# A change to a kernel

A Trainium2 kernel in raw Bass for eight cores. Each change is traced through the code before it is run; then its result is given, and at the end why.

## The inputs

From the reference program:

~~~python
kernel_name = 'mk_seq_preln_d1_jaxref_2048_8f7751'
def setup_inputs(seed: int = 0):
    np.random.seed(seed)
    _w = jnp.asarray
    def _L0_attn_setup():
        import jax, jax.numpy as jnp
        import numpy as np
        D_MODEL = 2048
        N_HEADS = 16
        HEAD_DIM = D_MODEL // N_HEADS
        LN_EPS = 1e-06
        NEG_INF = float('-inf')
        def _layernorm_scale_only(x, scale):
            mean = jnp.mean(x, axis=-1, keepdims=True)
            var = jnp.var(x, axis=-1, keepdims=True)
            return (x - mean) * jax.lax.rsqrt(var + LN_EPS) * scale
        key = jax.random.key(seed)
        ks = jax.random.split(key, 4)
        B, S = (2, 2048)
        x = jax.random.normal(ks[0], (B, S, D_MODEL), dtype=jnp.float32)
        Wqkv = jax.random.normal(ks[1], (D_MODEL, 3 * D_MODEL), dtype=jnp.float32) * 0.02
        q_ln_scale = jnp.ones((D_MODEL,), dtype=jnp.float32)
        k_ln_scale = jnp.ones((D_MODEL,), dtype=jnp.float32)
        out_W = jax.random.normal(ks[2], (D_MODEL, D_MODEL), dtype=jnp.float32) * 0.02
        return {'x': x, 'Wqkv': Wqkv, 'q_ln_scale': q_ln_scale, 'k_ln_scale': k_ln_scale, 'out_W': out_W}
    _L0_attn_in = _L0_attn_setup()
    def _L0_ffn_setup():
        import jax, jax.numpy as jnp
        import numpy as np
        DIM = 2048
        HID = 5632
        ZERO_POINT = 128.0
        def _qlinear(x, wq, scale):
            W = (wq.astype(jnp.float32) - ZERO_POINT) * scale[:, None]
            return jnp.einsum('bsd,hd->bsh', x, W)
        key = jax.random.key(seed)
        ks = jax.random.split(key, 7)
        B, S = (4, 2048)
        sg = jax.random.uniform(ks[1], (HID,)) * (0.02 / np.sqrt(DIM)) + 0.0001
        su = jax.random.uniform(ks[3], (HID,)) * (0.02 / np.sqrt(DIM)) + 0.0001
        sd = jax.random.uniform(ks[5], (DIM,)) * (0.02 / np.sqrt(HID)) + 0.0001
        return {'x': jax.random.normal(ks[0], (B, S, DIM), dtype=jnp.float32), 'wq_gate': jax.random.randint(ks[2], (HID, DIM), 0, 256, dtype=jnp.int32), 's_gate': sg, 'wq_up': jax.random.randint(ks[4], (HID, DIM), 0, 256, dtype=jnp.int32), 's_up': su, 'wq_down': jax.random.randint(ks[6], (DIM, HID), 0, 256, dtype=jnp.int32), 's_down': sd}
    _L0_ffn_in = _L0_ffn_setup()
    _d = {
        "L0_attn_x": _L0_attn_in["x"],
        "L0_attn_Wqkv": _L0_attn_in["Wqkv"],
        "L0_attn_q_ln_scale": _L0_attn_in["q_ln_scale"],
        "L0_attn_k_ln_scale": _L0_attn_in["k_ln_scale"],
        "L0_attn_out_W": _L0_attn_in["out_W"],
        "L0_ffn_wq_gate": _L0_ffn_in["wq_gate"],
        "L0_ffn_s_gate": _L0_ffn_in["s_gate"],
        "L0_ffn_wq_up": _L0_ffn_in["wq_up"],
        "L0_ffn_s_up": _L0_ffn_in["s_up"],
        "L0_ffn_wq_down": _L0_ffn_in["wq_down"],
        "L0_ffn_s_down": _L0_ffn_in["s_down"],
    }
    _x0 = _d["L0_attn_x"]
    _d["L0_attn_x"] = jax.random.normal(jax.random.fold_in(jax.random.key(seed), 1), (16, 2048, 2048), dtype=_x0.dtype)
    del _x0
    return _d
~~~

## The kernel

This version passes the check below. Parts that the changes do not touch are left out, as marked.

~~~python
import numpy as np
from contextlib import ExitStack
import concourse.bass as bass
import concourse.mybir as mybir
from concourse.bass_utils import run_bass_kernel_spmd
F32 = mybir.dt.float32
BF16 = mybir.dt.bfloat16
I32 = mybir.dt.int32
I8 = mybir.dt.int8
AF = mybir.ActivationFunctionType
ALU = mybir.AluOpType
AX = mybir.AxisListType
NCORES = 8
B, S, D = 16, 2048, 2048
BL = B // NCORES
T = BL * S
NT = T // 128
HID = 5632
NHC = HID // 128
NH = 16
E3 = 3 * D
EPS1 = 1e-5
# ... lines 23 to 29 stand in the diff
        self.ap = ap
    def at(self, off_b, shape, dtype):
        n = DT_SIZE[dtype]
        for x in shape[1:]:
            n *= x
        assert off_b % 64 == 0 and off_b + n <= ARENA_B, (off_b, n)
        v = self.ap[:, off_b:off_b + n].bitcast(dtype)
        if len(shape) == 2:
            return v
        if len(shape) == 3:
            return v.rearrange("p (a b) -> p a b", a=shape[1])
        raise ValueError(shape)
class Chain:
    def __init__(self, e, sem):
        self.e, self.sem, self.n, self.seen = e, sem, 0, 0
    def done(self, ins):
        self.n += 1
        ins.then_inc(self.sem, 1)
        return self.n
# ... lines 49 to 53 left out
STEPS = []
# ... lines 55 to 65 left out
GSTEP = 128
LAG = 5
NSLOT = GSTEP + LAG + 2
def interleave(grp):
    slots = NSLOT if grp < 3 else 0
    t = 0
    for j in range(4 * NHC):
        while t < slots and t * 150 < 2 * 150 + j * NSLOT:
# ... lines 74 to 79 stand in the diff
    nc = bass.Bass("TRN2", target_bir_lowering=False)
    X = nc.dram_tensor("k_x", [BL, S, D], F32, kind="ExternalInput").ap()
    WQKV = nc.dram_tensor("k_wqkv", [D, E3], F32, kind="ExternalInput").ap()
    QG = nc.dram_tensor("k_qg", [128, 16], F32, kind="ExternalInput").ap()
    KG = nc.dram_tensor("k_kg", [128, 16], F32, kind="ExternalInput").ap()
    WO = nc.dram_tensor("k_wo", [D, D], F32, kind="ExternalInput").ap()
    WG = nc.dram_tensor("k_wg", [NHC, 128, D], I32, kind="ExternalInput").ap()
    SG = nc.dram_tensor("k_sg", [128, NHC], F32, kind="ExternalInput").ap()
    WU = nc.dram_tensor("k_wu", [NHC, 128, D], I32, kind="ExternalInput").ap()
# ... lines 89 to 93 left out
    scr_qT = nc.dram_tensor("k_scr_qt", [BL, 16, 128, S], BF16, kind="Internal").ap()
    scr_kT = nc.dram_tensor("k_scr_kt", [BL, 16, 128, S], BF16, kind="Internal").ap()
    scr_v = nc.dram_tensor("k_scr_v", [BL, NH, 128, 16, 128], BF16, kind="Internal").ap()
    scr_cT = nc.dram_tensor("k_scr_ct", [BL, 16, 128, S], BF16, kind="Internal").ap()
    scr_xp = nc.dram_tensor("k_scr_xp", [T, D], F32, kind="Internal").ap()
    scr_wo = nc.dram_tensor("k_scr_wo", [128, 16, D], BF16, kind="Internal").ap()
    scr_wg = nc.dram_tensor("k_scr_wg", [NHC, 128, D], BF16, kind="Internal").ap()
    scr_wu = nc.dram_tensor("k_scr_wu", [NHC, 128, D], BF16, kind="Internal").ap()
    scr_tT = nc.dram_tensor("k_scr_tt", [NHC, 128, T], BF16, kind="Internal").ap()
    with ExitStack() as ctx:
        ident_bf = ctx.enter_context(nc.sbuf_tensor("k_identb", [128, 128], BF16))
        cmask = ctx.enter_context(nc.sbuf_tensor("k_cmask", [128, 128], BF16))
        vecs = ctx.enter_context(nc.sbuf_tensor("k_vecs", [128, 240], F32))
        smalls = ctx.enter_context(nc.sbuf_tensor("k_smalls", [128, 64], F32))
        stats = ctx.enter_context(nc.sbuf_tensor("k_stats", [128, 128], F32))
        arena_t = ctx.enter_context(nc.sbuf_tensor("k_arena", [128, ARENA_B], I8))
        psA_t = ctx.enter_context(nc.psum_tensor("k_psA", [128, 2048], F32))
        psB_t = ctx.enter_context(nc.psum_tensor("k_psB", [128, 2048], F32))
        A = Arena(arena_t[:, :])
        psA = psA_t[:, :]
        psB = psB_t[:, :]
        psAB = [psA, psB]
        qg_sb = vecs[:, 0:16]
        kg_sb = vecs[:, 16:32]
        g_sb = vecs[:, 32:48]
# ... lines 119 to 122 left out
        pmax = [smalls[:, 16 + i:17 + i] for i in range(4)]
        negmax = [smalls[:, 20 + i:21 + i] for i in range(4)]
# ... lines 125 to 128 left out
        one = smalls[:, 38:39]
        xst = [stats[:, 0:24], stats[:, 24:48]]
        qst = [stats[:, 48:72], stats[:, 72:96]]
        xmv = [stats[:, 96:98], stats[:, 98:100]]
# ... lines 133 to 135 left out
        xrs = [stats[:, 108:109], stats[:, 109:110]]
        qrs = [stats[:, 110:111], stats[:, 111:112]]
        qnm = [stats[:, 112:113], stats[:, 113:114]]
        def sem(name):
            return ctx.enter_context(nc.semaphore("s_" + name))
        s_dve = sem("dve")
        s_const, s_vld, s_vcp = sem("const"), sem("vld"), sem("vcp")
        s_xld, s_ht, s_hst = ([sem(n + "%d" % i) for i in range(3)] for n in ("xld", "ht", "hst"))
# ... lines 144 to 151 stand in the diff
        s_qg, s_sc, s_neg, s_ex, s_rz, s_pn, s_cx, s_cev = (
            sem(n) for n in ("qg", "sc", "neg", "ex", "rz", "pn", "cx", "cev"))
        s_wo32, s_wo, s_wost = sem("wo32"), sem("wo"), sem("wost")
        s_cld, s_x2ld, s_xpst, s_h2t = (
            [sem(n + "0"), sem(n + "1")] for n in ("cld", "x2ld", "xpst", "h2t"))
        s_omm, s_xp, s_ovar, s_osq, s_oh = (sem(n) for n in ("omm", "xp", "ovar", "osq", "oh"))
# ... lines 158 to 163 stand in the diff
        s_ddq, s_dmm, s_dev = sem("ddq"), sem("dmm"), sem("dev")
        wr_sb = [A.at(68 * KB, [128, 16, 2048], BF16), A.at(4 * KB, [128, 16, 2048], BF16)]
        hT_t = [A.at(o * KB, [128, 16, 128], BF16) for o in (132, 136, 140)]
        xa = [A.at(o * KB, [128, D], F32) for o in (144, 152, 160)]
        h_bf = [A.at(168 * KB, [128, D], BF16), A.at(172 * KB, [128, D], BF16)]
        tp_ps = [t.bitcast(BF16).rearrange("p (c t) -> p c t", c=16)
                 for t in (psB[:, 0:1024], psB[:, 1024:2048], psA[:, 0:1024])]
        q_bf = [A.at(176 * KB, [128, D], BF16), A.at(180 * KB, [128, D], BF16)]
# ... lines 172 to 196 stand in the diff
        tT_t = [A.at(106 * KB, [128, NHC, 512], BF16), A.at(0, [128, NHC, 512], BF16)]
        xp_t = [A.at(194 * KB, [128, 512], F32), A.at(196 * KB, [128, 512], F32)]
        y_t = [A.at(198 * KB, [128, 512], F32), A.at(200 * KB, [128, 512], F32)]
# ... lines 200 to 226 stand in the diff
            e.wait_ge(s_cst[0], 256 * (grp + 1))
            e.wait_ge(s_cst[1], 256 * (grp + 1))
        def wait_proj_done(e, grp):
            e.wait_ge(s_omm, 32 * (grp + 1))
# ... lines 231 to 253 left out
        def sync_program(e):
# ... lines 255 to 268 left out
            def qk_transpose(n):
                e.wait_ge(s_qn, n + 1)
                if n >= 2:
                    e.wait_ge(s_qst[n % 2], 16 * (n // 2))
                e.dma_start_transpose(out=qkT_stage[n % 2], in_=q_bf[n % 2]).then_inc(s_qt[n % 2], 16)
            for i in range(3):
                x_load(i)
# ... lines 276 to 310 stand in the diff
                    e.wait_ge(s_xpst[i % 2], 16 * (i // 2))
                e.dma_start(out=xpa[i // 8][i % 2], in_=X[s, t0:t0 + 128, :]).then_inc(s_x2ld[i % 2], 16)
            def h2_transpose(i):
# ... lines 314 to 323 stand in the diff
                proj_loads(8 * grp + 1)
                if grp:
                    e.wait_ge(s_wost, 16)
                    for p in range(4):
                        e.wait_ge(s_gu, 88 * grp - 12 + 3 * p)
# ... lines 329 to 335 stand in the diff
                    if i % 8 < 6:
                        proj_loads(i + 2)
# ... lines 338 to 365 left out
        def gpsimd_program(e):
# ... lines 367 to 400 left out
            def dequantise(u):
                e.wait_ge(s_ild[u % 2], 16 * (u // 2 + 1))
                if u >= 2:
                    e.wait_ge(s_ist[u % 2], 16 * (u // 2))
                e.tensor_scalar(out=gu_bf[u % 2], in0=gu_i32[u % 2], scalar1=-128.0, scalar2=one,
# ... lines 406 to 430 stand in the diff
                e.wait_ge(s_ex, PIECES_TO[k])
# ... lines 432 to 438 stand in the diff
                    q_gamma(NH * grp)
                if t % 8 == 6 and t < GSTEP - 8:
# ... lines 441 to 446 stand in the diff
                e.wait_ge(s_mu, 2 * n + 2)
# ... lines 448 to 459 stand in the diff
                    e.wait_ge(s_xp, 4 * i + 4)
                    e.dma_start(out=scr_xp[s * S + t0:s * S + t0 + 128, :], in_=xpa[grp][i % 2]
                                ).then_inc(s_xpst[i % 2], 16)
                for kind, j in interleave(grp):
                    if kind == "slot":
                        slot(grp + 1, j)
                        continue
# ... lines 467 to 472 stand in the diff
                e.wait_ge(s_dev, m + 1)
                e.dma_start(out=Y[i // 16, (i % 16) * 128:(i % 16 + 1) * 128, q * 512:(q + 1) * 512],
                            in_=y_t[m % 2]).then_inc(s_y[m % 2], 16)
        def tensor_program(e):
            e.wait_ge(s_const, 2)
            def qkv_tile(n, d):
# ... lines 479 to 485 left out
                for es in range(4):
                    ins = e.matmul(psAB[n % 2][:, es * 512:(es + 1) * 512], hT_t[n % 3][:, d, :],
# ... lines 488 to 490 left out
            for i in range(3):
                e.wait_ge(s_xh, i + 1)
                for d in range(16):
                    ins = e.transpose(tp_ps[i][:, d, :], h_bf[i % 2][:, d * 128:(d + 1) * 128], ident_bf[:, :])
                ins.then_inc(s_tp, 1)
            e.wait_ge(s_h0, 3)
# ... lines 497 to 525 stand in the diff
                ins.then_inc(s_sc, 1)
            def context(hi):
                s, qt, h, sub, k_len, p0 = STEPS[4 * hi + 3]
                hd = hi // 2
                for i in range(4):
                    e.wait_ge(s_pt[i], 16 * (hi + 1))
                e.wait_ge(s_vvld[h % 3], 16 * head_uses(hd))
                if hi >= 2:
                    e.wait_ge(s_cev, hi - 1)
# ... lines 535 to 542 stand in the diff
                if t < GSTEP:
                    scores(k, 0)
                if t >= LAG + 3 and (t - LAG) % 4 == 3 and t - LAG < GSTEP:
                    context((k - LAG) // 4)
                if t < GSTEP and STEPS[k][4] > 1024:
                    scores(k, 1)
            def proj(i, es):
                grp, w = i // 8, 4 * i + es
                if es == 0:
# ... lines 552 to 559 stand in the diff
                        e.wait_ge(s_mu, 88 * grp)
# ... lines 561 to 567 stand in the diff
                c, hf, up = j // 4, j % 4 // 2, j % 2
                n = NHC * grp + c
                if c == 0 and not up:
                    e.wait_ge(s_h2t[0], 16 * (4 * grp + 2 * hf + 2))
# ... lines 572 to 588 stand in the diff
                        proj(i, es)
                for kind, j in interleave(grp):
                    if kind == "slot":
# ... lines 592 to 609 left out
        def vector_program(e):
# ... lines 611 to 661 left out
            def row_max(k, pn):
                s, qt, h, sub, k_len, p0 = STEPS[k]
# ... lines 664 to 674 stand in the diff
                if k >= 4:
                    e.wait_ge(s_ex, PIECES_TO[k - 4])
                e.tensor_tensor(out=negmax[k % 4], in0=pmax[(k % 2) * 2], in1=pmax[(k % 2) * 2 + 1], op=ALU.min
                                ).then_inc(s_neg, 1)
            def row_sum(k):
                s, qt, h, sub, k_len, p0 = STEPS[k]
# ... lines 681 to 687 left out
            def slot(grp, t):
                k = GSTEP * grp + t
                if t < GSTEP:
                    at = row_max(k, 0)
                    if STEPS[k][4] > 1024:
                        join_max(k, row_max(k, 1))
                if 1 <= t <= GSTEP:
                    row_sum(k - 1)
            def proj_norm(i):
# ... lines 697 to 707 left out
                e.bn_aggr(out=xmv[b], in_=xst[b]).then_inc(s_ovar, 1)
                e.wait_ge(s_osq, i + 1)
# ... lines 710 to 716 stand in the diff
                n = NHC * grp + c
                if not up:
                    e.wait_ge(s_th, 2 * n + hf + 1)
                    e.scalar_tensor_tensor(out=sig_sb[hf], in0=sig_sb[hf], scalar=1.0, in1=gm_ps[0],
                                           op0=ALU.add, op1=ALU.mult).then_inc(s_ga, 1)
# ... lines 722 to 764 left out
        def scalar_program(e):
            e.wait_ge(s_const, 2)
            def x_root(i):
                e.wait_ge(s_xvar, i + 1)
# ... lines 769 to 780 stand in the diff
                e.dma_start(out=gu_i32[u % 2], in_=(WU if u % 2 else WG)[u // 2]).then_inc(s_ild[u % 2], 16)
            def h_copy(i):
                e.wait_ge(s_tp, i + 1)
                e.activation(out=hT_t[i], in_=tp_ps[i], func=AF.Identity).then_inc(s_h0, 1)
# ... lines 785 to 790 left out
            for n in range(2 * NT):
# ... lines 792 to 797 left out
                q_room(n)
                e.activation(out=q_bf[n % 2], in_=psAB[n % 2], func=AF.Identity, bias=qnm[n % 2], scale=qrs[n % 2]
# ... lines 800 to 836 stand in the diff
                e.wait_ge(s_neg, k + 1)
# ... lines 838 to 844 stand in the diff
                n, at = divmod(t - LAG, 4)
                if n >= 1 and at == 0:
                    context_evacuate(32 * grp + n - 1)
                if n >= 1 and at == 1:
                    context_store(32 * grp + n - 1)
                    if n % 2 == 0 and n // 2 + 2 < NH:
                        head_loads(NH * grp + n // 2 + 2)
                if grp and t == 3:
                    head_loads(NH * grp + 1)
                if grp and t == 5:
                    head_loads(NH * grp + 2)
                if t < GSTEP:
                    exponentials(GSTEP * grp + t)
# ... lines 858 to 889 stand in the diff
                    e.wait_ge(s_ovar, i + 1)
# ... lines 891 to 907 stand in the diff
                        continue
# ... lines 909 to 918 stand in the diff
        block.tensor(tensor_program)
        block.vector(vector_program)
# ... lines 921 to 958 left out
~~~

## The check

Each version is built for the chip and then run in the instruction-level simulator with its race detector on. The run must end, and the outputs must be finite and agree with the reference within bounds. A version can fail by a data race, a semaphore race, a deadlock, NaN or inf, wrong values, a read of memory that it has not written, or a refusal by the build. The simulator fills memory that was never written with NaN and refuses most reads of bytes that still belong to an earlier tile.

## Change 1, to the kernel above

~~~diff
--- before.py
+++ after.py
@@ -23,7 +23,7 @@
 EPS2 = 1e-6
 ISQ = float(1.0 / np.sqrt(128.0))
 KB = 1024
-ARENA_B = 204 * KB
+ARENA_B = 206 * KB
 DT_SIZE = {F32: 4, BF16: 2, I32: 4, I8: 1}
 class Arena:
     def __init__(self, ap):
@@ -74,6 +74,16 @@
             yield "slot", t
             t += 1
         yield "chunk", j
+V0 = 40
+def v_order():
+    t = 0
+    for c in range(4 * NT):
+        while t < NSLOT and t * 84 < (c - V0) * NSLOT:
+            yield "slot", t
+            t += 1
+        yield "chunk", c
+KU, VU = 28, 28
+SPLIT = (KU + VU) // 2
 def pieces_of(k_len):
     return [(k0, min(1024, k_len - k0)) for k0 in range(0, k_len, 1024)]
 def build_nc():
@@ -144,8 +154,10 @@
         s_xvar, s_xsq, s_xh = sem("xvar"), sem("xsq"), sem("xh")
         s_tp, s_h0 = sem("tp"), sem("h0")
         s_w = [[sem("w%s%d" % (n, i)) for i in range(4)] for n in ("q", "k", "v")]
-        s_qt, s_qst, s_vst = ([sem(n + "0"), sem(n + "1")] for n in ("qt", "qst", "vst"))
+        s_qt, s_qst = ([sem(n + "0"), sem(n + "1")] for n in ("qt", "qst"))
         s_mm, s_qvar, s_qsq, s_qr, s_qn = (sem(n) for n in ("mm", "qvar", "qsq", "qr", "qn"))
+        s_vst = [sem("vst%d" % i) for i in range(4)]
+        s_vmm, s_vev = sem("vmm"), sem("vev")
         s_qkld, s_vvld = ([sem(n + "%d" % i) for i in range(3)] for n in ("qkld", "vvld"))
         s_pt = [sem("pt%d" % i) for i in range(4)]
         s_cst = [sem("cst0"), sem("cst1")]
@@ -158,6 +170,8 @@
         s_ild, s_ist, s_gbl, s_ubl, s_tst = (
             [sem(n + "0"), sem(n + "1")] for n in ("ild", "ist", "gbl", "ubl", "tst"))
         s_idq, s_g, s_gu, s_th, s_ga, s_mu = (sem(n) for n in ("idq", "g", "gu", "th", "ga", "mu"))
+        s_gld, s_uld, s_gst, s_ust = ([sem(n + "0"), sem(n + "1")] for n in ("gld", "uld", "gst", "ust"))
+        s_gdq, s_udq = sem("gdq"), sem("udq")
         s_sdb = sem("sdb")
         s_tld = [[sem("tld%d%d" % (b, p)) for p in range(4)] for b in range(2)]
         s_dld, s_xpld, s_y = ([sem(n + "0"), sem(n + "1")] for n in ("dld", "xpld", "y"))
@@ -172,25 +186,38 @@
         qkT_stage = [A.at(184 * KB, [128, 16, 128], BF16), A.at(188 * KB, [128, 16, 128], BF16)]
         gu_i32 = [A.at(144 * KB, [128, 2048], I32), A.at(152 * KB, [128, 2048], I32)]
         gu_bf = [A.at(160 * KB, [128, 2048], BF16), A.at(164 * KB, [128, 2048], BF16)]
-        h2T_sb = A.at(0, [128, 16, 1024], BF16)
-        kT_h = [A.at(o * KB, [128, S], BF16) for o in (32, 36, 40)]
-        vT_h = [A.at(o * KB, [128, 16, 128], BF16) for o in (44, 48, 52)]
-        qT_h = [A.at(o * KB, [128, 1024], BF16) for o in (56, 58, 60)]
-        p_bf = [A.at(o * KB, [128, S], BF16) for o in (62, 66, 70)]
-        psc_bf = [A.at(o * KB, [128, S], BF16) for o in (74, 78, 82, 86)]
-        pT_sb = [A.at(o * KB, [128, 16, 512], BF16) for o in (90, 106)]
-        cT_h = [A.at(122 * KB, [128, 512], BF16), A.at(123 * KB, [128, 512], BF16)]
-        sc_ps = [psA[:, 0:1024], psA[:, 1024:2048], psB[:, 1024:2048]]
+        half_i32 = [A.at(144 * KB, [128, 1024], I32), A.at(148 * KB, [128, 1024], I32)]
+        half_bf = [A.at(152 * KB, [128, 1024], BF16), A.at(154 * KB, [128, 1024], BF16)]
+        v_stage = [A.at(o * KB, [128, 512], BF16) for o in (176, 177, 178, 179)]
+        h2T_sb = [A.at((68 if g == 0 else 0) * KB, [128, 16, 1024], BF16) for g in range(4)]
+        at_k = [(172, 174, 180), (132, 134, 136), (32, 36, 40), (32, 36, 40)]
+        at_v = [(182, 184, 186), (138, 140, 142), (44, 48, 52), (44, 48, 52)]
+        at_q = [(188, 190, 192), (144, 146, 148), (56, 58, 60), (56, 58, 60)]
+        at_p = [(194, 196, 198), (150, 152, 154), (62, 66, 70), (62, 66, 70)]
+        at_s = [(200, 202, 0, 2), (156, 158, 160, 162), (74, 78, 82, 86), (74, 78, 82, 86)]
+        at_t = [(156, 164), (100, 108), (90, 106), (90, 106)]
+        at_c = [(204, 205), (116, 117), (122, 123), (122, 123)]
+        kmax = [1024, 1024, 2048, 2048]
+        kT_h = [[A.at(o * KB, [128, kmax[g]], BF16) for o in at_k[g]] for g in range(4)]
+        vT_h = [[A.at(o * KB, [128, kmax[g] // 128, 128], BF16) for o in at_v[g]] for g in range(4)]
+        qT_h = [[A.at(o * KB, [128, 1024], BF16) for o in at_q[g]] for g in range(4)]
+        p_bf = [[A.at(o * KB, [128, kmax[g]], BF16) for o in at_p[g]] for g in range(4)]
+        psc_bf = [[A.at(o * KB, [128, kmax[g]], BF16) for o in at_s[g]] for g in range(4)]
+        pT_sb = [[A.at(o * KB, [128, kmax[g] // 128, 512], BF16) for o in at_t[g]] for g in range(4)]
+        cT_h = [[A.at(o * KB, [128, 512], BF16) for o in at_c[g]] for g in range(4)]
+        sc_ps = [psA[:, 0:1024], psA[:, 1024:2048]]
         ctx_ps = [psB[:, 0:512], psB[:, 512:1024]]
         gm_ps = [psB[:, 1024:1536], psB[:, 1536:2048]]
-        wo_sb = [A.at((126 if g == 0 else 62) * KB, [128, 16, D], BF16) for g in range(4)]
-        xpa = [[A.at((o + (90 if g == 0 else 126)) * KB, [128, D], F32) for o in (0, 8)] for g in range(4)]
-        cT_t = [A.at(36 * KB, [128, 16, 128], BF16), A.at(40 * KB, [128, 16, 128], BF16)]
-        h2_bf = [A.at(48 * KB, [128, D], BF16), A.at(52 * KB, [128, D], BF16)]
-        wg_bf = [A.at(190 * KB, [128, 2048], BF16), A.at(174 * KB, [128, 2048], BF16)]
-        wu_bf = [A.at(194 * KB, [128, 2048], BF16), A.at(178 * KB, [128, 2048], BF16)]
-        sig_sb = [A.at(182 * KB, [128, 512], F32), A.at(184 * KB, [128, 512], F32)]
-        tT_sb = [A.at(198 * KB, [128, 1024], BF16), A.at(200 * KB, [128, 1024], BF16)]
+        wo_sb = [A.at(o * KB, [128, 16, D], BF16) for o in (4, 100, 62, 62)]
+        xpa = [[A.at((o + b) * KB, [128, D], F32) for b in (0, 8)] for o in (164, 164, 126, 126)]
+        cT_t = [[A.at((o + b) * KB, [128, 16, 128], BF16) for b in (0, 4)] for o in (116, 36, 36, 36)]
+        h2_bf = [[A.at((o + b) * KB, [128, D], BF16) for b in (0, 4)] for o in (124, 48, 48, 48)]
+        wg_i32 = [A.at(0, [128, 2048], I32), A.at(8 * KB, [128, 2048], I32)]
+        wu_i32 = [A.at(16 * KB, [128, 2048], I32), A.at(24 * KB, [128, 2048], I32)]
+        wg_bf = [A.at(180 * KB, [128, 2048], BF16), A.at(184 * KB, [128, 2048], BF16)]
+        wu_bf = [A.at(188 * KB, [128, 2048], BF16), A.at(192 * KB, [128, 2048], BF16)]
+        sig_sb = [A.at(196 * KB, [128, 512], F32), A.at(198 * KB, [128, 512], F32)]
+        tT_sb = [A.at(200 * KB, [128, 1024], BF16), A.at(202 * KB, [128, 1024], BF16)]
         sd_b = A.at(44 * KB, [128, D], F32)
         wd_i32 = [A.at(52 * KB, [128, 2, 512], I32), A.at(56 * KB, [128, 2, 512], I32)]
         wd_bf = [A.at(62 * KB, [128, NHC, 512], BF16), A.at(150 * KB, [128, NHC, 512], BF16)]
@@ -200,27 +227,25 @@
         def tokens(i):
             s, g = GROUPS[i // 8]
             return s, g * 1024 + i % 8 * 128
-        def score_buffer(p):
-            return p % 3 if p < GSTEP else (p - GSTEP) % 2
+        def v_bank(c):
+            return psA[:, c * 512:(c + 1) * 512] if c < 4 else gm_ps[c % 2]
         def head_uses(hd):
             grp, h = divmod(hd, NH)
             return grp * (6 if h % 3 == 0 else 5) + h // 3 + 1
-        def dequant_turns(n):
-            def upto(m):
-                return max(0, 4 * (m - 8) // 3) if m <= NT else 32 + 7 * (m - NT) // 4
-            return range(upto(n - NT), upto(n - NT + 1)) if n >= NT else range(0)
+        def dequant_turns(m):
+            def upto(x):
+                return max(0, (x - 8) * KU // (NT - 8))
+            return range(upto(m), upto(m + 1))
+        def gate_loads(n):
+            return n // 2 + 1 - (0 if n < NHC else (NHC - SPLIT) // 2)
         def h_wait(e, n):
             if n < 3:
                 e.wait_ge(s_h0, n + 1)
             else:
                 e.wait_ge(s_ht[n % 3], 16 * (n // 3))
-        def wait_qkv_done(e):
-            e.wait_ge(s_mm, 3 * NT)
-            e.wait_ge(s_qn, 3 * NT)
-            e.wait_ge(s_qst[0], 16 * NT)
-            e.wait_ge(s_qst[1], 16 * NT)
-            e.wait_ge(s_vst[0], 16 * (NT // 2))
-            e.wait_ge(s_vst[1], 16 * (NT // 2))
+        def wait_k_done(e):
+            e.wait_ge(s_mm, 2 * NT)
+            e.wait_ge(s_qn, 2 * NT)
         def wait_attention_done(e, grp):
             e.wait_ge(s_cx, 32 * (grp + 1))
             e.wait_ge(s_pn, GSTEP * (grp + 1))
@@ -276,35 +301,37 @@
             x_load(3)
             def h_load(n):
                 i = n % NT
-                e.wait_ge(s_mm, n - 2)
+                if n - 3 < 2 * NT:
+                    e.wait_ge(s_mm, n - 2)
+                else:
+                    e.wait_ge(s_vmm, 4 * (n - 2 - 2 * NT))
                 e.wait_ge(s_hst[i % 3], 16 * (i // 3 + 1))
                 if n < NT + 3:
                     e.wait_ge(s_hst[n % 3], 16 * ((n - 3) // 3 + 1))
                 e.dma_start(out=hT_t[n % 3], in_=scr_hT[i].rearrange("p (c t) -> p c t", c=16)
                             ).then_inc(s_ht[n % 3], 16)
-            for n in range(3 * NT - 2):
+            for n in range(2 * NT):
                 if n + 4 < NT:
                     x_load(n + 4)
                 if 3 <= n + 2 < NT:
                     h_transpose(n + 2)
                 elif n:
                     h_load(n + 2)
-                if n < 2 * NT:
-                    qk_transpose(n)
-            wait_qkv_done(e)
+                qk_transpose(n)
             def p_transpose(k):
                 s, qt, h, sub, k_len, p0 = STEPS[k]
                 hi = k // 4
                 e.wait_ge(s_pn, k + 1)
                 if hi >= 2 and sub == 0:
                     e.wait_ge(s_cx, hi - 1)
-                e.dma_start_transpose(out=pT_sb[hi % 2][:, 0:k_len // 128, sub * 128:(sub + 1) * 128],
-                                      in_=psc_bf[k % 4][:, 0:k_len]).then_inc(s_pt[k % 4], 16)
+                grp = k // GSTEP
+                e.dma_start_transpose(out=pT_sb[grp][hi % 2][:, 0:k_len // 128, sub * 128:(sub + 1) * 128],
+                                      in_=psc_bf[grp][k % 4][:, 0:k_len]).then_inc(s_pt[k % 4], 16)
             def proj_loads(i):
                 s, t0 = tokens(i)
                 if i >= 2:
                     e.wait_ge(s_omm, 4 * (i - 1))
-                e.dma_start(out=cT_t[i % 2], in_=scr_cT[s, :, :, t0:t0 + 128].rearrange("c p t -> p c t")
+                e.dma_start(out=cT_t[i // 8][i % 2], in_=scr_cT[s, :, :, t0:t0 + 128].rearrange("c p t -> p c t")
                             ).then_inc(s_cld[i % 2], 16)
                 if i >= 2:
                     e.wait_ge(s_oh, i - 1)
@@ -314,10 +341,15 @@
                 e.wait_ge(s_oh, i + 1)
                 if i % 8 == 0:
                     e.wait_ge(s_gu, 88 * (i // 8))
-                e.dma_start_transpose(out=h2T_sb[:, :, i % 8 * 128:(i % 8 + 1) * 128], in_=h2_bf[i % 2]
+                e.dma_start_transpose(out=h2T_sb[i // 8][:, :, i % 8 * 128:(i % 8 + 1) * 128], in_=h2_bf[i // 8][i % 2]
                                       ).then_inc(s_h2t[i % 2], 16)
-            for k in range(GSTEP):
-                p_transpose(k)
+            for kind, j in v_order():
+                if kind == "slot":
+                    if j < GSTEP:
+                        p_transpose(j)
+                elif j % 4 == 0 and j // 4 + 2 < NT:
+                    h_load(2 * NT + j // 4 + 2)
+            e.wait_ge(s_vmm, 4 * NT)
             for grp in range(4):
                 wait_attention_done(e, grp)
                 proj_loads(8 * grp)
@@ -329,7 +361,7 @@
                         e.dma_start(out=wo_sb[grp][:, 4 * p:4 * p + 4, :], in_=scr_wo[:, 4 * p:4 * p + 4, :]
                                     ).then_inc(s_wo, 16)
                 if grp == 0:
-                    e.wait_ge(s_wo32, 16)
+                    e.wait_ge(s_wo32, 64)
                     e.dma_start(out=scr_wo, in_=wo_sb[0]).then_inc(s_wost, 16)
                 for i in range(8 * grp, 8 * grp + 8):
                     h2_transpose(i)
@@ -406,25 +438,35 @@
                                 op0=ALU.add, op1=ALU.mult).then_inc(s_idq, 1)
                 e.wait_ge(s_idq, u + 1)
                 e.dma_start(out=(scr_wu if u % 2 else scr_wg)[u // 2], in_=gu_bf[u % 2]).then_inc(s_ist[u % 2], 16)
+            def half_dequantise(v):
+                u, x = KU + v // 2, v % 2
+                e.wait_ge(s_ild[x], 16 * (KU // 2 + v // 2 + 1))
+                e.wait_ge(s_ist[0], 16 * (KU // 2 + (v // 2 if x == 0 else 0)))
+                e.wait_ge(s_ist[1], 16 * (KU // 2 + (v // 2 if x else 0)))
+                e.tensor_scalar(out=half_bf[x], in0=half_i32[x], scalar1=-128.0, scalar2=one,
+                                op0=ALU.add, op1=ALU.mult).then_inc(s_idq, 1)
+                e.wait_ge(s_idq, KU + v + 1)
+                e.dma_start(out=(scr_wu if u % 2 else scr_wg)[u // 2, :, x * 1024:(x + 1) * 1024], in_=half_bf[x]
+                            ).then_inc(s_ist[x], 16)
+            def v_store(c):
+                i, es = divmod(c, 4)
+                s, blk = divmod(i, 16)
+                e.wait_ge(s_vev, c + 1)
+                e.dma_start(out=scr_v[s, 4 * es:4 * es + 4, :, blk, :].rearrange("h t d -> t h d"),
+                            in_=v_stage[c % 4].rearrange("p (h d) -> p h d", h=4)).then_inc(s_vst[c % 4], 16)
             for n in range(NT, 2 * NT):
                 qk_store(n)
                 if n % 3 == 0 and n // 3 < 19:
                     qkv_weights(2, 0, n // 3 - 11)
-                for u in dequant_turns(n - 1):
+                for u in dequant_turns(n - NT - 1):
                     dequantise(u)
-            for i in range(NT):
-                s, blk = divmod(i, 16)
-                for u in dequant_turns(2 * NT + i - 1):
-                    dequantise(u)
-                e.wait_ge(s_qn, 2 * NT + i + 1)
-                e.dma_start(out=scr_v[s, :, :, blk, :].rearrange("h t d -> t h d"),
-                            in_=q_bf[i % 2].rearrange("p (h d) -> p h d", h=NH)).then_inc(s_vst[i % 2], 16)
-            for u in dequant_turns(3 * NT - 1):
+            for u in dequant_turns(NT - 1):
                 dequantise(u)
             def q_gamma(hd):
                 h = hd % 16
+                grp = hd // NH
                 e.wait_ge(s_qkld[h % 3], 32 * head_uses(hd))
-                e.tensor_scalar(out=qT_h[h % 3], in0=qT_h[h % 3], scalar1=1.0, scalar2=g_sb[:, h:h + 1],
+                e.tensor_scalar(out=qT_h[grp][h % 3], in0=qT_h[grp][h % 3], scalar1=1.0, scalar2=g_sb[:, h:h + 1],
                                 op0=ALU.mult, op1=ALU.mult).then_inc(s_qg, 1)
             def p_scale(k):
                 k_len = STEPS[k][4]
@@ -432,7 +474,8 @@
                 e.wait_ge(s_rz, k + 1)
                 if k >= 4:
                     e.wait_ge(s_pt[k % 4], 16 * (k // 4))
-                e.tensor_scalar(out=psc_bf[k % 4][:, 0:k_len], in0=p_bf[k % 3][:, 0:k_len], scalar1=1.0,
+                grp = k // GSTEP
+                e.tensor_scalar(out=psc_bf[grp][k % 4][:, 0:k_len], in0=p_bf[grp][k % 3][:, 0:k_len], scalar1=1.0,
                                 scalar2=rz[k % 4], op0=ALU.mult, op1=ALU.mult).then_inc(s_pn, 1)
             def slot(grp, t):
                 if t == 0:
@@ -441,6 +484,28 @@
                     q_gamma(NH * grp + t // 8 + 1)
                 if 1 <= t <= GSTEP:
                     p_scale(GSTEP * grp + t - 1)
+            def gate_dequantise(n):
+                m = n - SPLIT
+                e.wait_ge(s_gld[n % 2], 16 * (m // 2 + 1))
+                e.wait_ge(s_g, 2 * n - 2)
+                if m >= 2:
+                    e.wait_ge(s_gst[n % 2], 16 * (m // 2))
+                e.tensor_scalar(out=wg_bf[n % 2], in0=wg_i32[n % 2], scalar1=-128.0, scalar2=one,
+                                op0=ALU.add, op1=ALU.mult).then_inc(s_gdq, 1)
+            def up_dequantise(n):
+                m = n - SPLIT
+                e.wait_ge(s_uld[n % 2], 16 * (m // 2 + 1))
+                e.wait_ge(s_gu, 2 * n - 2)
+                if m >= 2:
+                    e.wait_ge(s_ust[n % 2], 16 * (m // 2))
+                e.tensor_scalar(out=wu_bf[n % 2], in0=wu_i32[n % 2], scalar1=-128.0, scalar2=one,
+                                op0=ALU.add, op1=ALU.mult).then_inc(s_udq, 1)
+            def gate_store(n):
+                e.wait_ge(s_gdq, n - SPLIT + 1)
+                e.dma_start(out=scr_wg[n], in_=wg_bf[n % 2]).then_inc(s_gst[n % 2], 16)
+            def up_store(n):
+                e.wait_ge(s_udq, n - SPLIT + 1)
+                e.dma_start(out=scr_wu[n], in_=wu_bf[n % 2]).then_inc(s_ust[n % 2], 16)
             def t_store(n):
                 grp, c = divmod(n, NHC)
                 s, t0 = tokens(8 * grp)
@@ -448,12 +513,20 @@
                 e.dma_start(out=scr_tT[c, :, s * S + t0:s * S + t0 + 1024], in_=tT_sb[n % 2]
                             ).then_inc(s_tst[n % 2], 16)
             e.wait_ge(s_vcp, 1)
-            wait_qkv_done(e)
-            e.wait_ge(s_ist[0], 16 * NHC)
-            e.wait_ge(s_ist[1], 16 * NHC)
-            e.dma_start(out=wo_sb[0], in_=WO.rearrange("(c p) e -> p c e", p=128)).then_inc(s_wo32, 16)
-            for t in range(NSLOT):
-                slot(0, t)
+            wait_k_done(e)
+            for kind, j in v_order():
+                if kind == "slot":
+                    slot(0, j)
+                    continue
+                if j:
+                    v_store(j - 1)
+                if j % 16 == 8 and j < 64:
+                    e.dma_start(out=wo_sb[0][:, j // 4 - 2:j // 4 + 2, :],
+                                in_=WO[(j // 4 - 2) * 128:(j // 4 + 2) * 128, :].rearrange("(c p) e -> p c e", p=128)
+                                ).then_inc(s_wo32, 16)
+                if j % 2 == 0 and 1 <= j // 2 <= 2 * VU:
+                    half_dequantise(j // 2 - 1)
+            v_store(4 * NT - 1)
             for grp in range(4):
                 for i in range(8 * grp, 8 * grp + 8):
                     s, t0 = tokens(i)
@@ -467,6 +540,13 @@
                     n = NHC * grp + j // 4
                     if j % 4 == 1 and j > 4:
                         t_store(n - 1)
+                    if grp == 0 and j % 4 == 2 and SPLIT <= n + 2 < NHC:
+                        gate_dequantise(n + 2)
+                    if grp == 0 and j % 4 == 3 and SPLIT <= n + 2 < NHC:
+                        gate_store(n + 2)
+                        up_dequantise(n + 2)
+                    if grp == 0 and j % 4 == 0 and SPLIT <= n + 1 < NHC:
+                        up_store(n + 1)
                 t_store(NHC * grp + NHC - 1)
             for m in range(128):
                 q, i = divmod(m, NT)
@@ -497,29 +577,42 @@
             for d in range(16):
                 qkv_tile(0, d)
                 qkv_tile(1, d)
-            for n in range(2, 3 * NT):
+            for n in range(2, 2 * NT):
                 for d in range(16):
                     qkv_tile(n, d)
-            wait_qkv_done(e)
+            def v_chunk(c):
+                i, es = divmod(c, 4)
+                n = 2 * NT + i
+                if es == 0:
+                    h_wait(e, n)
+                if c < 6:
+                    e.wait_ge(s_qn, 2 * NT - (1 if c < 4 else 0))
+                else:
+                    e.wait_ge(s_vev, c - 1)
+                for d in range(16):
+                    if c == 0 and d % 4 == 0:
+                        e.wait_ge(s_w[2][d // 4], 32)
+                    ins = e.matmul(v_bank(c), hT_t[n % 3][:, d, :], wr_sb[0][:, d, es * 512:(es + 1) * 512],
+                                   start=(d == 0), stop=(d == 15))
+                ins.then_inc(s_vmm, 1)
             def scores(k, pn):
                 s, qt, h, sub, k_len, p0 = STEPS[k]
                 hd = k // 8
                 pcs = pieces_of(k_len)
                 k0, kw = pcs[pn]
                 p = p0 + pn
-                b = score_buffer(p)
+                b = p % 2
                 if k % 8 == 0 and pn == 0:
                     e.wait_ge(s_qkld[h % 3], 32 * head_uses(hd))
                     e.wait_ge(s_qg, hd + 1)
-                if p >= GSTEP:
+                if p >= 2:
                     e.wait_ge(s_ex, p - 1)
-                elif p >= 3:
-                    e.wait_ge(s_ex, p - 2)
+                grp = k // GSTEP
                 q0 = (k % 8) * 128
                 for ks in range(0, kw, 512):
                     w = min(512, kw - ks)
-                    ins = e.matmul(sc_ps[b][:, ks:ks + w], qT_h[h % 3][:, q0:q0 + 128],
-                                   kT_h[h % 3][:, k0 + ks:k0 + ks + w], start=True,
+                    ins = e.matmul(sc_ps[b][:, ks:ks + w], qT_h[grp][h % 3][:, q0:q0 + 128],
+                                   kT_h[grp][h % 3][:, k0 + ks:k0 + ks + w], start=True,
                                    stop=(k0 + ks + w < k_len))
                 if pn == len(pcs) - 1:
                     ins = e.matmul(sc_ps[b][:, kw - 128:kw], ident_bf[:, :], cmask[:, :], start=False, stop=True)
@@ -535,8 +628,8 @@
                 nkc = (qt + 1) * 4
                 for kc in range(nkc):
                     jlo = max(0, kc - qt * 4)
-                    ins = e.matmul(ctx_ps[hi % 2][:, jlo * 128:512], vT_h[h % 3][:, kc, :],
-                                   pT_sb[hi % 2][:, kc, jlo * 128:512], start=(kc == 0), stop=(kc == nkc - 1))
+                    ins = e.matmul(ctx_ps[hi % 2][:, jlo * 128:512], vT_h[hi // 32][h % 3][:, kc, :],
+                                   pT_sb[hi // 32][hi % 2][:, kc, jlo * 128:512], start=(kc == 0), stop=(kc == nkc - 1))
                 ins.then_inc(s_cx, 1)
             def slot(grp, t):
                 k = GSTEP * grp + t
@@ -552,8 +645,8 @@
                     e.wait_ge(s_cld[i % 2], 16 * (i // 2 + 1))
                 if w % 32 == 0:
                     if grp == 0:
-                        e.wait_ge(s_wo32, 16)
-                        e.wait_ge(s_ex, GSTEP)
+                        e.wait_ge(s_wo32, 64)
+                        e.wait_ge(s_vev, 4 * NT)
                     else:
                         e.wait_ge(s_wo, 64 * grp)
                         e.wait_ge(s_ga, 88 * grp)
@@ -561,7 +654,7 @@
                 elif w % 32 >= 2:
                     e.wait_ge(s_xp, w - 1)
                 for d in range(16):
-                    ins = e.matmul(gm_ps[es % 2], cT_t[i % 2][:, d, :], wo_sb[grp][:, d, es * 512:(es + 1) * 512],
+                    ins = e.matmul(gm_ps[es % 2], cT_t[grp][i % 2][:, d, :], wo_sb[grp][:, d, es * 512:(es + 1) * 512],
                                    start=(d == 0), stop=(d == 15))
                 ins.then_inc(s_omm, 1)
             def gate_up(grp, j):
@@ -572,17 +665,22 @@
                     e.wait_ge(s_h2t[1], 16 * (4 * grp + 2 * hf + 2))
                 if c == 0 and hf == 0:
                     e.wait_ge(s_xp, 32 * (grp + 1))
-                if hf == 0:
-                    e.wait_ge((s_ubl if up else s_gbl)[n % 2], 16 * (n // 2 + 1))
+                if hf == 0 and SPLIT <= n < NHC:
+                    e.wait_ge(s_udq if up else s_gdq, n - SPLIT + 1)
+                elif hf == 0:
+                    e.wait_ge((s_ubl if up else s_gbl)[n % 2], 16 * gate_loads(n))
                 if 2 * n + hf:
                     e.wait_ge(s_mu if up else s_ga, 2 * n + hf)
                 w = (wu_bf if up else wg_bf)[n % 2]
                 for d in range(16):
-                    ins = e.matmul(gm_ps[up], w[:, d * 128:(d + 1) * 128], h2T_sb[:, d, hf * 512:(hf + 1) * 512],
+                    ins = e.matmul(gm_ps[up], w[:, d * 128:(d + 1) * 128], h2T_sb[grp][:, d, hf * 512:(hf + 1) * 512],
                                    start=(d == 0), stop=(d == 15))
                 ins.then_inc(s_gu if up else s_g, 1)
-            for t in range(NSLOT):
-                slot(0, t)
+            for kind, j in v_order():
+                if kind == "slot":
+                    slot(0, j)
+                else:
+                    v_chunk(j)
             for grp in range(4):
                 for i in range(8 * grp, 8 * grp + 8):
                     for es in range(4):
@@ -664,11 +762,11 @@
                 k0, kw = pieces_of(k_len)[pn]
                 e.wait_ge(s_sc, p0 + pn + 1)
                 if k_len > 1024:
-                    return own.done(e.reduce_max(pmax[(k % 2) * 2 + pn], sc_ps[score_buffer(p0 + pn)][:, 0:kw],
+                    return own.done(e.reduce_max(pmax[(k % 2) * 2 + pn], sc_ps[(p0 + pn) % 2][:, 0:kw],
                                                  axis=AX.X, negate=True))
                 if k >= 4:
                     e.wait_ge(s_ex, PIECES_TO[k - 4])
-                e.reduce_max(negmax[k % 4], sc_ps[score_buffer(p0 + pn)][:, 0:kw], axis=AX.X, negate=True
+                e.reduce_max(negmax[k % 4], sc_ps[(p0 + pn) % 2][:, 0:kw], axis=AX.X, negate=True
                              ).then_inc(s_neg, 1)
             def join_max(k, at):
                 own.after(at)
@@ -710,7 +808,7 @@
                 own.after(own.done(e.reciprocal(xrs[b], xsd[b])))
                 if i >= 2:
                     e.wait_ge(s_h2t[b], 16 * (i // 2))
-                e.tensor_scalar(out=h2_bf[b], in0=xpa[grp][b], scalar1=xmv[b][:, 0:1], scalar2=xrs[b],
+                e.tensor_scalar(out=h2_bf[grp][b], in0=xpa[grp][b], scalar1=xmv[b][:, 0:1], scalar2=xrs[b],
                                 op0=ALU.subtract, op1=ALU.mult).then_inc(s_oh, 1)
             def gate_up(grp, j):
                 c, hf, up = j // 4, j % 4 // 2, j % 2
@@ -769,12 +867,8 @@
                 e.activation(out=xsd[i % 2], in_=xmv[i % 2][:, 1:2], func=AF.Sqrt, bias=eps1, scale=1.0
                              ).then_inc(s_xsq, 1)
             def q_room(n):
-                if n < 2:
-                    return
-                if n - 2 < 2 * NT:
-                    e.wait_ge(s_qt[n % 2], 16 * ((n - 2) // 2 + 1))
-                else:
-                    e.wait_ge(s_vst[n % 2], 16 * ((n - 2 - 2 * NT) // 2 + 1))
+                if n >= 2:
+                    e.wait_ge(s_qt[n % 2], 16 * (n // 2))
             def gate_up_load(u):
                 if u >= 2:
                     e.wait_ge(s_idq, u - 1)
@@ -800,37 +894,36 @@
                              ).then_inc(s_qn, 1)
                 if n == NT:
                     e.wait_ge(s_xh, NT)
-                for u in dequant_turns(n):
+                for u in dequant_turns(n - NT):
                     gate_up_load(u)
             def head_loads(hd):
                 grp, h = divmod(hd, NH)
                 s, g = GROUPS[grp]
                 b = h % 3
-                kmax = (g + 1) * 1024
                 if h >= 3:
                     e.wait_ge(s_cx, 2 * (hd - 2))
                 elif grp:
                     e.wait_ge(s_cx, 32 * grp)
-                    if h:
+                    if h and grp > 1:
                         e.wait_ge(s_omm, 32 * grp)
                         e.wait_ge(s_h2t[0], 64 * grp)
                         e.wait_ge(s_h2t[1], 64 * grp)
                 if hd == NH:
-                    e.wait_ge(s_vst[0], 16 * (NT // 2))
-                    e.wait_ge(s_vst[1], 16 * (NT // 2))
-                e.dma_start(out=qT_h[b], in_=scr_qT[s, h, :, g * 1024:(g + 1) * 1024]).then_inc(s_qkld[b], 16)
-                e.dma_start(out=kT_h[b][:, 0:kmax], in_=scr_kT[s, h, :, 0:kmax]).then_inc(s_qkld[b], 16)
-                e.dma_start(out=vT_h[b][:, 0:kmax // 128, :], in_=scr_v[s, h, :, 0:kmax // 128, :]
+                    for x in range(4):
+                        e.wait_ge(s_vst[x], 16 * NT)
+                e.dma_start(out=qT_h[grp][b], in_=scr_qT[s, h, :, g * 1024:(g + 1) * 1024]).then_inc(s_qkld[b], 16)
+                e.dma_start(out=kT_h[grp][b], in_=scr_kT[s, h, :, 0:kmax[grp]]).then_inc(s_qkld[b], 16)
+                e.dma_start(out=vT_h[grp][b], in_=scr_v[s, h, :, 0:kmax[grp] // 128, :]
                             ).then_inc(s_vvld[b], 16)
             def context_evacuate(hi):
                 e.wait_ge(s_cx, hi + 1)
                 if hi >= 2:
                     e.wait_ge(s_cst[hi % 2], 16 * (hi // 2))
-                e.activation(out=cT_h[hi % 2], in_=ctx_ps[hi % 2], func=AF.Identity).then_inc(s_cev, 1)
+                e.activation(out=cT_h[hi // 32][hi % 2], in_=ctx_ps[hi % 2], func=AF.Identity).then_inc(s_cev, 1)
             def context_store(hi):
                 s, qt, h = STEPS[4 * hi][0:3]
                 e.wait_ge(s_cev, hi + 1)
-                e.dma_start(out=scr_cT[s, h, :, qt * 512:(qt + 1) * 512], in_=cT_h[hi % 2]
+                e.dma_start(out=scr_cT[s, h, :, qt * 512:(qt + 1) * 512], in_=cT_h[hi // 32][hi % 2]
                             ).then_inc(s_cst[hi % 2], 16)
             def exponentials(k):
                 s, qt, h, sub, k_len, p0 = STEPS[k]
@@ -838,7 +931,7 @@
                 if k >= 3:
                     e.wait_ge(s_pn, k - 2)
                 for pn, (k0, kw) in enumerate(pieces_of(k_len)):
-                    e.activation(out=p_bf[k % 3][:, k0:k0 + kw], in_=sc_ps[score_buffer(p0 + pn)][:, 0:kw],
+                    e.activation(out=p_bf[k // GSTEP][k % 3][:, k0:k0 + kw], in_=sc_ps[(p0 + pn) % 2][:, 0:kw],
                                  func=AF.Exp, bias=negmax[k % 4], scale=1.0,
                                  accum_out=zacc[(k % 4) * 2 + pn]).then_inc(s_ex, 1)
             def slot(grp, t):
@@ -858,32 +951,62 @@
             def gate_weights(n):
                 if n >= 2:
                     e.wait_ge(s_g, 2 * n - 2)
+                if n >= NHC:
+                    e.wait_ge(s_gst[n % 2], 8 * (NHC - SPLIT))
                 e.dma_start(out=wg_bf[n % 2], in_=scr_wg[n % NHC]).then_inc(s_gbl[n % 2], 16)
             def up_weights(n):
                 if n >= 2:
                     e.wait_ge(s_gu, 2 * n - 2)
+                if n >= NHC:
+                    e.wait_ge(s_ust[n % 2], 8 * (NHC - SPLIT))
                 e.dma_start(out=wu_bf[n % 2], in_=scr_wu[n % NHC]).then_inc(s_ubl[n % 2], 16)
+            def gate_integers(n):
+                if n == SPLIT:
+                    e.wait_ge(s_wost, 16)
+                if n >= SPLIT + 2:
+                    e.wait_ge(s_gdq, n - SPLIT - 1)
+                e.dma_start(out=wg_i32[n % 2], in_=WG[n]).then_inc(s_gld[n % 2], 16)
+            def up_integers(n):
+                if n >= SPLIT + 2:
+                    e.wait_ge(s_udq, n - SPLIT - 1)
+                e.dma_start(out=wu_i32[n % 2], in_=WU[n]).then_inc(s_uld[n % 2], 16)
             def gate_tanh(n, hf):
                 c = n % NHC
                 e.wait_ge(s_g, 2 * n + hf + 1)
                 if n:
                     e.wait_ge(s_mu, 2 * (n - 1) + hf + 1)
                 e.activation(out=sig_sb[hf], in_=gm_ps[0], func=AF.Tanh, scale=sgh_sb[:, c:c + 1]).then_inc(s_th, 1)
-            for n in range(2 * NT, 3 * NT):
-                e.wait_ge(s_mm, n + 1)
-                q_room(n)
-                e.activation(out=q_bf[n % 2], in_=psAB[n % 2], func=AF.Identity).then_inc(s_qn, 1)
-                for u in dequant_turns(n):
-                    gate_up_load(u)
-                if n == 2 * NT + 24:
+            def half_load(v):
+                u, x = KU + v // 2, v % 2
+                if v >= 2:
+                    e.wait_ge(s_idq, KU + v - 1)
+                else:
+                    e.wait_ge(s_idq, KU)
+                e.dma_start(out=half_i32[x], in_=(WU if u % 2 else WG)[u // 2, :, x * 1024:(x + 1) * 1024]
+                            ).then_inc(s_ild[x], 16)
+            def v_evacuate(c):
+                e.wait_ge(s_vmm, c + 1)
+                if c == 0:
+                    e.wait_ge(s_qt[0], 16 * NT)
+                if c >= 4:
+                    e.wait_ge(s_vst[c % 4], 16 * (c // 4))
+                e.activation(out=v_stage[c % 4], in_=v_bank(c), func=AF.Identity).then_inc(s_vev, 1)
+            for kind, j in v_order():
+                if kind == "slot":
+                    slot(0, j)
+                    continue
+                v_evacuate(j)
+                if j % 2 == 0 and j // 2 < 2 * VU:
+                    half_load(j // 2)
+                if j == V0 - 4:
                     e.wait_ge(s_qst[0], 16 * NT)
                     e.wait_ge(s_qst[1], 16 * NT)
-                    e.wait_ge(s_vst[0], 16 * 8)
-                    e.wait_ge(s_vst[1], 16 * 8)
+                    e.wait_ge(s_qt[0], 16 * NT)
+                    e.wait_ge(s_qt[1], 16 * NT)
+                    for x in range(4):
+                        e.wait_ge(s_vst[x], 16 * 8)
                     for hd in range(3):
                         head_loads(hd)
-            for t in range(NSLOT):
-                slot(0, t)
             e.wait_ge(s_vcp, 2)
             for grp in range(4):
                 for i in range(8 * grp, 8 * grp + 8):
@@ -891,17 +1014,16 @@
                     e.activation(out=xsd[i % 2], in_=xmv[i % 2][:, 1:2], func=AF.Sqrt, bias=eps1, scale=1.0
                                  ).then_inc(s_osq, 1)
                     if i == 0:
-                        e.wait_ge(s_ist[0], 16 * NHC)
-                        e.wait_ge(s_ist[1], 16 * NHC)
-                        gate_weights(0)
-                        up_weights(0)
+                        wait_attention_done(e, 0)
+                        e.wait_ge(s_ist[0], 16 * (KU // 2 + VU))
+                        e.wait_ge(s_ist[1], 16 * (KU // 2 + VU))
+                        for n in range(2):
+                            gate_weights(n)
+                            up_weights(n)
                     if i % 8 == 2 and grp < 3:
                         head_loads(NH * (grp + 1))
-                if grp == 0:
-                    e.wait_ge(s_omm, 32)
-                    e.wait_ge(s_wost, 16)
-                    gate_weights(1)
-                up_weights(NHC * grp + 1)
+                if grp:
+                    up_weights(NHC * grp + 1)
                 for kind, j in interleave(grp):
                     if kind == "slot":
                         slot(grp + 1, j)
@@ -909,10 +1031,14 @@
                     n = NHC * grp + j // 4
                     if j % 2 == 0:
                         gate_tanh(n, j % 4 // 2)
-                    if j % 4 == 0 and j and n + 1 < 4 * NHC:
+                    if j % 4 == 0 and j and (n + 1 < SPLIT or NHC <= n + 1 < 4 * NHC):
                         up_weights(n + 1)
-                    if j % 4 == 2 and n + 2 < 4 * NHC:
+                    if j % 4 == 2 and (n + 2 < SPLIT or NHC <= n + 2 < 4 * NHC):
                         gate_weights(n + 2)
+                    if j % 4 == 0 and SPLIT <= n + 3 < NHC:
+                        gate_integers(n + 3)
+                    if j % 4 == 2 and SPLIT <= n + 3 < NHC:
+                        up_integers(n + 3)
         block = ctx.enter_context(nc.Block())
         block.sync(sync_program)
         block.gpsimd(gpsimd_program)
~~~

### Trace

1. The hunks in order.
   - `ARENA_B` becomes 206 KB.
   - `v_order`, `V0 = 40`, `KU = VU = 28` and `SPLIT = 28` are new.
   - Semaphore list `s_vst` grows from two to four; `s_vmm`, `s_vev`, `s_gld/s_uld/s_gst/s_ust` and `s_gdq/s_udq` are new.
   - Arena views: `half_*`, `v_stage` (176 to 180 KB), per-group attention buffers, `wo_sb`, `xpa`, `cT_t`, `h2_bf` and the MLP buffers. `sc_ps` shrinks to psA.
   - Helpers: `v_bank`, `dequant_turns`, `gate_loads`, and `wait_k_done` in place of `wait_qkv_done`.
   - Sync: `h_load` counts `s_vmm`, group 0 transposes are interleaved, then `s_vmm` is awaited.
   - GpSimd: half dequantisation, `v_store`, gate/up dequantisation, and WO in four casting DMAs.
   - Tensor: `v_chunk` interleaved with slots, and new waits in `proj` and `gate_up`.
   - Vector: buffer names only.
   - Scalar: `v_evacuate`, `half_load`, moved `head_loads`, integer loads.

2. Space. The highest end is `cT_h[0][1]` at 205 KB plus 1 KB, which is 206 KB = 210944 bytes and equals `ARENA_B`. The other tensors are 256 + 256 + 960 + 256 + 512 = 2240 bytes, 213184 in all. The Trainium skill gives about 208 KiB usable, 212992 bytes. The excess is 192 bytes against an approximate figure: 224 − 16 KiB is exactly 212992. Is the build refused? That turns on whether this builder reserves the whole 16 KiB, and no printed line shows it. The question stays open as a risk.

3. `v_order`. With NSLOT = 135, slots come before chunk c while `t * 84 < (c - 40) * 135`. At c = 41, t = 0 and 1 are yielded. Slot 134 needs 11256 < (c − 40)·135; c = 123 gives 11205 and c = 124 gives 11340. All slots therefore precede chunk 124, and chunks 124 to 127 follow the last slot.

4. PSUM. Chunks 0 to 3 use psA after `s_qn` reaches 63, so n = 62 has left psA. Chunks 4 and 5 use `gm_ps` after `s_qn` reaches 64. Chunk 6 waits `s_vev` 5, so chunk 4 is evacuated. Can scores of slot 0 hit an unread psA? Chunk 40 precedes them and waited `s_vev` 39. Group 0 `proj` waits `s_vev` 128 before `gm_ps`. Closed.

5. hT rotation. `h_load(66)` waits `s_mm` 64; `h_load(67)` waits `s_vmm` 4·(67−2−64) = 4, so tile 64 is finished; `h_load(95)` at j = 116 waits 116. Does Sync's `p_transpose(t)`, which needs GpSimd slot t+1, form a ring with these loads? hT runs two tiles ahead, eight chunks, while slot t+1 is at most about one chunk away. No ring.

6. Half dequantisation. `dequant_turns` gives 28 units, 14 per parity. `half_load(0)` waits `s_idq` 28. `half_dequantise(0)` awaits 16·15 on `s_ild[0]` and 224 on both `s_ist`, which clears the old `gu_bf` at 160 to 168 KB before any `s_pn` and so before `pT_sb[0]` is written. For v = 2, `s_ist[0]` must reach 240, the store of v = 0. The last is v = 55, at j = 112. The final count 16·42 equals 14 + 28 stores per parity. Closed.

7. `v_stage` and first uses. `v_evacuate(0)` waits `s_qt[0]` 512, so every transpose from `q_bf[0]` (176 to 180 KB) has completed. Chunk c ≥ 4 waits `s_vst[c%4]` at 16·(c//4). At j = 36 the head loads wait 128 on each `s_vst`; chunk 32 cannot be stored until evacuation 32 has itself seen 128, so the count is unambiguous. `qkT_stage` and `q_bf[1]` are covered by `s_qst` and `s_qt[1]`. Closed on this side.

8. Who next writes 176 to 180 KB? `xpa[0]` is at 164 + 0 and 164 + 8 KB, each [128, 2048] F32, 8 KB. `xpa[0][1]` covers 172 to 180 KB, and so all four `v_stage` buffers. The writer is Sync's `e.dma_start(out=xpa[i // 8][i % 2], in_=X[s, t0:t0 + 128, :])` at i = 1. Its guards in `proj_loads` are under `i >= 2`, so they do nothing for i = 1.

9. What has Sync awaited by then? First `e.wait_ge(s_vmm, 4 * NT)`, the last V matmul. Then `wait_attention_done(e, 0)`: `s_cx` 32, `s_pn` 128, and both `s_cst` 256. Do these imply the last evacuations and stores? The last context store is in slot 134, which by step 3 precedes chunk 124, so `s_cst` says nothing of chunks 124 to 127. Chunk 127's matmuls waited `s_vev` 126, which covers evacuations 0 to 125 only. Nothing in `s_vmm` covers `v_evacuate(126)` or `v_evacuate(127)`, writing 178 and 179 KB; evacuation 127 can only start after that same `s_vmm` value.

10. Do the stores help? `v_store(124..127)` read `v_stage` and signal `s_vst`, which no printed Sync line between the V phase and `proj_loads(1)` waits on. The `s_vst` 16·NT wait is on Scalar at `hd == NH`, at i = 2 of group 0, later and on another engine. The Trainium skill says that DMAs are ordered only by completion semaphores, so queue order does not help either. At least the Scalar write of `v_stage[3]` and the DMA read of it are unordered with the X load over the same bytes. Either scr_v for the last token block or the residual tile can be corrupted as well.

11. Neighbouring reuse. `xpa[0][0]` (164 to 172 KB) covers `pT_sb[0][1]`, closed by `s_cx` 32. `cT_t[0]` and `h2_bf[0]` cover V weights, closed by `s_vmm` 128. `cT_h[1]` at 116 KB covers `cT_t[0]`, closed by `s_cx` of later in-order matmuls. Group 1 buffers at 144 to 156 KB cover the half buffers, closed by Scalar's `s_ist` 672.

12. MLP split. `gate_loads(44)` is 22 + 1 − 8 = 15, after 14 loads on that parity. `gate_integers(28)` waits `s_wost` and follows group 0's projection. `gate_weights(44)` waits `s_gst[0]` 128, eight stores. Closed.

13. Forecast. The fault of steps 8 to 10 holds on every schedule, because no wait chain joins the X load for token tile 1 to V evacuations 126 and 127 or to the last V stores. The space question of step 2 is only possible. The race detector should report the X load into `xpa[0][1]` against `v_stage`.

Verdict before the run: it fails with a data race (chance of passing: 5 in 100).

### Result

The version was refused by the build.

~~~text
AssertionError: ran out of SBUF while allocating tensor k_arena (dt.int8[128, 210944]); need 210944B, have 210592B (base=18752, top=229344)
  line 1071, in kernel: _NC_CACHE["nc"] = build_nc()
  line 119, in build_nc: arena_t = ctx.enter_context(nc.sbuf_tensor("k_arena", [128, ARENA_B], I8))
~~~

## Trying a fix

Step 2 left the space open. The message settles it: `k_arena` needs 210944 bytes, and `base=18752` to `top=229344` leaves 210592, so it is 352 short. The changed line `ARENA_B = 206 * KB` sets this off, because `cT_h[0][1]` ends at 206 KB. The views printed for V and group 0 fill every kilobyte below, so one must be freed. `v_stage` is the easiest to shrink: three buffers release 179 KB for `cT_h[0][1]`, and 205 KB is 209920 bytes. Evacuation c must then await store c − 3. A build refusal also hides steps 8 to 10: `xpa[0][1]`, loaded by Sync, covers `v_stage`, yet Sync awaits no last V store. Sync needs all four `s_vst` totals, 16·NT each, since 128 stores give 32 per semaphore.

~~~diff
--- before.py
+++ after.py
@@ -24,5 +24,5 @@
 ISQ = float(1.0 / np.sqrt(128.0))
 KB = 1024
-ARENA_B = 206 * KB
+ARENA_B = 205 * KB
 DT_SIZE = {F32: 4, BF16: 2, I32: 4, I8: 1}
 class Arena:
@@ -189,5 +189,5 @@
         half_i32 = [A.at(144 * KB, [128, 1024], I32), A.at(148 * KB, [128, 1024], I32)]
         half_bf = [A.at(152 * KB, [128, 1024], BF16), A.at(154 * KB, [128, 1024], BF16)]
-        v_stage = [A.at(o * KB, [128, 512], BF16) for o in (176, 177, 178, 179)]
+        v_stage = [A.at(o * KB, [128, 512], BF16) for o in (176, 177, 178)]
         h2T_sb = [A.at((68 if g == 0 else 0) * KB, [128, 16, 1024], BF16) for g in range(4)]
         at_k = [(172, 174, 180), (132, 134, 136), (32, 36, 40), (32, 36, 40)]
@@ -197,5 +197,5 @@
         at_s = [(200, 202, 0, 2), (156, 158, 160, 162), (74, 78, 82, 86), (74, 78, 82, 86)]
         at_t = [(156, 164), (100, 108), (90, 106), (90, 106)]
-        at_c = [(204, 205), (116, 117), (122, 123), (122, 123)]
+        at_c = [(204, 179), (116, 117), (122, 123), (122, 123)]
         kmax = [1024, 1024, 2048, 2048]
         kT_h = [[A.at(o * KB, [128, kmax[g]], BF16) for o in at_k[g]] for g in range(4)]
@@ -351,4 +351,6 @@
                     h_load(2 * NT + j // 4 + 2)
             e.wait_ge(s_vmm, 4 * NT)
+            for x in range(4):
+                e.wait_ge(s_vst[x], 16 * NT)
             for grp in range(4):
                 wait_attention_done(e, grp)
@@ -454,5 +456,5 @@
                 e.wait_ge(s_vev, c + 1)
                 e.dma_start(out=scr_v[s, 4 * es:4 * es + 4, :, blk, :].rearrange("h t d -> t h d"),
-                            in_=v_stage[c % 4].rearrange("p (h d) -> p h d", h=4)).then_inc(s_vst[c % 4], 16)
+                            in_=v_stage[c % 3].rearrange("p (h d) -> p h d", h=4)).then_inc(s_vst[c % 4], 16)
             for n in range(NT, 2 * NT):
                 qk_store(n)
@@ -989,7 +991,7 @@
                 if c == 0:
                     e.wait_ge(s_qt[0], 16 * NT)
-                if c >= 4:
-                    e.wait_ge(s_vst[c % 4], 16 * (c // 4))
-                e.activation(out=v_stage[c % 4], in_=v_bank(c), func=AF.Identity).then_inc(s_vev, 1)
+                if c >= 3:
+                    e.wait_ge(s_vst[(c - 3) % 4], 16 * ((c - 3) // 4 + 1))
+                e.activation(out=v_stage[c % 3], in_=v_bank(c), func=AF.Identity).then_inc(s_vev, 1)
             for kind, j in v_order():
                 if kind == "slot":
~~~

The arena now fits with 672 bytes spare. The next store on the semaphore awaited by evacuation c is store c + 1, which follows that wait, so each count is unambiguous. `cT_h[0][1]` at 179 KB follows `s_qt[0]` and is drained by `s_cst` before `xpa[0][1]` is loaded. Sync's new waits need only GpSimd stores that need nothing later from Sync. The remaining risk is a hazard in left-out lines, which the build refusal kept from being tested. Chance of passing: 66 in 100.

The patched version passed the check.

The run confirms that a 205 KB arena fits and that the patched version passes; it was not run on a chip. The patch cures the fault for the check. It gives up one of the four `v_stage` buffers, so evacuation c awaits store c − 3 instead of c − 4. Sync's four waits also hold back `proj_loads(0)`, which does not touch `v_stage`; they could stand just before the load of `xpa[0][1]`. No run tested them alone.

## Why change 1 failed

The build places `k_arena` before any instruction is checked, and the whole arena must fit between the end of the earlier tensors and the top. The base is the 2240 bytes that step 2 counts, plus 16384, the descriptor scratch that the Trainium skill gives for SBUF, plus 128 bytes that no printed line names; the top is 32 below 224 KiB. Before the change, 204 KB was 208896 bytes and left 1696 to spare.

On a chip. The build refuses this version, so no program exists and nothing reaches a chip.

The trace in hindsight. Step 2 stopped short. It had a sum 192 bytes over 224 − 16 KiB and still left refusal as a risk, because it called the reserve unproved and the limit approximate. The real gap was those 192 bytes plus the 128 at the base and the 32 at the top. Step 13 then ranked the overflow below a race, although a refused build comes before any run.

The race of steps 8 to 10 stands by the code as traced, but no run showed it: the build refused the failing version, and the patched version already carries the `s_vst` waits on Sync.

To carry over. When a change grows an arena sized near the SBUF limit, add every other tensor and the 16 KiB reserve in bytes, and treat a sum over 224 KiB, or less than the further 160 bytes of this build below it, as a likely refusal that comes before any race.
